# A change to a kernel

A Trainium2 kernel in Tile for eight cores. Each change is traced through the code before it is run; then its result is given, and at the end why.

## The inputs

From the reference program:

~~~python
kernel_name = 'mk_perceiver_d1_seqx_r2_e9bed4'
~~~

The reference program's inputs, by name, type and shape, before any split over the cores:

~~~text
x: bfloat16 [4, 128, 512]
ctx_1024: bfloat16 [4, 2048, 512]
L0_xattn_Wq: bfloat16 [512, 1024]
L0_xattn_bq: bfloat16 [1024]
L0_xattn_Wk: bfloat16 [512, 1024]
L0_xattn_bk: bfloat16 [1024]
L0_xattn_Wv: bfloat16 [512, 1024]
L0_xattn_bv: bfloat16 [1024]
L0_xattn_Wo: bfloat16 [1024, 512]
L0_xattn_bo: bfloat16 [512]
L0_attn_head_mask: bfloat16 [16]
L0_attn_qkv_w: bfloat16 [1536, 512]
L0_attn_qkv_b: bfloat16 [1536]
L0_attn_fc_w: bfloat16 [512, 512]
L0_attn_fc_b: bfloat16 [512]
L0_ffn_sim_matrix: bfloat16 [512, 16]
L0_ffn_gates: bfloat16 [16]
L0_ffn_q_proj: bfloat16 [16, 512, 128]
L0_ffn_k_proj: bfloat16 [16, 512, 128]
L0_ffn_v_proj: bfloat16 [16, 512, 128]
L0_ffn_o_proj: bfloat16 [16, 128, 512]
~~~

## The kernel

This version passes the check below.

~~~python
import numpy as np
from concourse import mybir, bass
from concourse.masks import make_identity
from concourse.replica_groups import get_cc_xor_peer_info
from concourse.kernels.custom_comms.operand import DstId, remote_transfer
BF = mybir.dt.bfloat16
F32 = mybir.dt.float32
I32 = mybir.dt.int32
AF = mybir.ActivationFunctionType
ALU = mybir.AluOpType
AX = mybir.AxisListType
ET = mybir.EngineType
GROUPS = [list(range(8))]
def input_shard_spec():
    b = ("core_a", "core_b")
    return {
        "x": (b, None, None),
        "ctx_1024": (b, None, None),
        "L0_xattn_Wq": (None, "hbm"),
        "L0_xattn_bq": ("hbm",),
        "L0_xattn_Wk": (None, "hbm"),
        "L0_xattn_bk": ("hbm",),
        "L0_xattn_Wv": (None, "hbm"),
        "L0_xattn_bv": ("hbm",),
        "L0_xattn_Wo": ("hbm", None),
        "L0_attn_head_mask": ("hbm",),
        "L0_attn_qkv_w": ("hbm", None),
        "L0_attn_qkv_b": ("hbm",),
        "L0_attn_fc_w": (None, "hbm"),
        "L0_ffn_q_proj": (None, None, "hbm"),
        "L0_ffn_k_proj": (None, None, "hbm"),
        "L0_ffn_v_proj": (None, None, "hbm"),
        "L0_ffn_o_proj": (None, None, "hbm"),
    }
def kernel(tc, ins, outs):
    nc = tc.nc
    V, A, PE, G = nc.vector, nc.scalar, nc.tensor, nc.gpsimd
    x, ctx = ins["x"], ins["ctx_1024"]
    i = {k.replace("L0_", ""): v[(slice(None),) * len(v.shape)] for k, v in ins.items()}
    out = outs[0][:, :, :]
    with tc.sbuf_pool(name="c", bufs=1) as cp, nc.allow_non_contiguous_dma(reason="small bias loads"):
        pools = [cp]
        def T(name, shape, dt=BF):
            return pools[-1].tile(shape, dt, name=name)
        s1 = tc.sbuf_pool(name="s1", bufs=1, side=None)
        s1p = s1.__enter__()
        x_sb = T("x_sb", [128, 512])
        wk = s1p.tile([128, 4, 512], BF, name="wk")
        wq = s1p.tile([128, 4, 512], BF, name="wq")
        wv = s1p.tile([128, 4, 512], BF, name="wv")
        wo = T("wo", [128, 4, 512])
        cT = s1p.tile([128, 4, 2048], BF, name="cT")
        r4 = lambda w: w.rearrange("(c p) n -> p c n", p=128)
        wkr = r4(i["xattn_Wk"])
        nc.sync.dma_start_transpose(out=cT[:, :, 0:512], in_=ctx[0, 0:512, :])
        nc.scalar.dma_start(out=wk[:, :, 0:256], in_=wkr[:, :, 0:256])
        nc.scalar.dma_start(out=x_sb[:], in_=x[0])
        nc.scalar.dma_start(out=wk[:, :, 256:512], in_=wkr[:, :, 256:512])
        nc.scalar.dma_start(out=wq[:], in_=r4(i["xattn_Wq"]))
        nc.scalar.dma_start(out=wv[:], in_=r4(i["xattn_Wv"]))
        for g in range(1, 4):
            nc.sync.dma_start_transpose(out=cT[:, :, g * 512:(g + 1) * 512], in_=ctx[0, g * 512:(g + 1) * 512, :])
        eps5, eps12 = T("eps5", [128, 1], F32), T("eps12", [128, 1], F32)
        V.memset(eps5[:], 1e-5)
        V.memset(eps12[:], 1e-12)
        junk = T("junk", [128, 1], F32)
        zeros = T("zeros", [128, 512])
        V.memset(zeros[:], 0.0)
        one1 = T("one1", [1, 128])
        V.memset(one1[:], 1.0)
        half1 = T("half1", [1, 128])
        V.memset(half1[:], 0.5)
        def rowload(name, ap, n):
            t = T(name + "_r", [1, n])
            G.dma_start(out=t[:], in_=ap.unsqueeze(0))
            return t
        bk_r = rowload("bk", i["xattn_bk"], 512)
        bq_r = rowload("bq", i["xattn_bq"], 512)
        ident = T("ident", [128, 128])
        make_identity(nc, ident[:])
        sim_b = T("sim_b", [128, 4, 16])
        G.dma_start(out=sim_b[:], in_=i["ffn_sim_matrix"].rearrange("(p c) e -> p c e", c=4))
        gat_r = rowload("gat", i["ffn_gates"], 16)
        bvB = s1p.tile([128, 512], BF, name="bvB")
        G.dma_start(out=bvB[:], in_=i["xattn_bv"].unsqueeze(0).to_broadcast([128, 512]))
        qkvb_r = rowload("qkvb", i["attn_qkv_b"], 768)
        hm_r = rowload("hm", i["attn_head_mask"], 8)
        bo_r = rowload("bo", i["xattn_bo"], 512)
        fcb_r = rowload("fcb", i["attn_fc_b"], 512)
        identf = T("identf", [128, 128], F32)
        G.tensor_copy(identf[:], ident[:])
        cmask = T("cmask", [128, 128])
        G.memset(cmask[:], 0.0)
        G.affine_select(out=cmask[:], in_=cmask[:], compare_op=ALU.is_ge, fill=-1e30, base=0,
                        pattern=[[-1, 128]], channel_multiplier=1)
        ones = T("ones", [128, 128], F32)
        G.memset(ones[:], 1.0)
        rep = T("rep", [128, 8], F32)
        BIG = 3e38
        G.memset(rep[:], -BIG)
        simf = T("simf", [128, 4, 16], F32)
        G.tensor_copy(simf[:], sim_b[:])
        sq = T("sq", [128, 4, 16], F32)
        G.tensor_tensor(out=sq[:], in0=simf[:], in1=simf[:], op=ALU.mult)
        qkvb_p = T("qkvb_p", [1, 2, 3, 128])
        for a in range(2):
            G.tensor_copy(qkvb_p[:, a].rearrange("o j (r k) -> o j r k", r=4),
                          qkvb_r[:, a * 384:(a + 1) * 384].rearrange("o (r j k) -> o j r k", r=4, j=3))
        hm_p = T("hm_p", [1, 8, 32])
        G.tensor_copy(hm_p[:], hm_r[:].unsqueeze(2).to_broadcast([1, 8, 32]))
        hmf = hm_p[:].rearrange("o h k -> o (h k)")
        wqkvT = T("wqkvT", [128, 4, 768])
        fcT = T("fcT", [128, 2, 512])
        wqk = T("wqk", [128, 2, 4, 256])
        w5 = wqkvT[:].rearrange("p c (h j k) -> p c h j k", h=8, j=3)
        W3 = [T("w3" + nm, [128, 16, 4, 64]) for nm in ("q", "k", "v")]
        wo3 = T("wo3", [128, 16, 256])
        par = nc.sync.partition_id() % 2
        late = []
        late.append(lambda: nc.sync.dma_start_transpose(out=wqkvT[:], in_=i["attn_qkv_w"][:, :]))
        late.append(lambda: (nc.sync.dma_start(out=wo[:], in_=r4(i["xattn_Wo"])),
                             nc.sync.dma_start_transpose(out=fcT[:], in_=i["attn_fc_w"][:, :])))
        def w3load(j, qt):
            nm = "qkv"[j]
            nc.sync.dma_start(out=W3[j][:, qt * 4:qt * 4 + 4],
                              in_=i[f"ffn_{nm}_proj"][qt * 4:qt * 4 + 4].rearrange("e (p c) h -> p e c h", c=4))
        def woload(hh):
            for own in range(2):
                row0 = par * 64 if own == 0 else 64 - par * 64
                nc.sync.dma_start(out=wo3[64 * own:64 * own + 64, 8 * hh:8 * hh + 8, :],
                                  in_=i["ffn_o_proj"][8 * hh:8 * hh + 8, bass.ds(row0, 64), :].rearrange("e h n -> h e n"))
        for qt in range(0, 4, 2):
            for j in range(2):
                late.append(lambda j=j, qt=qt: (w3load(j, qt), w3load(j, qt + 1)))
        late.append(lambda: (w3load(2, 0), w3load(2, 1)))
        late.append(lambda: (w3load(2, 2), w3load(2, 3), woload(0), woload(1)))
        def rsqrt(dst, src, scale, eps, n=2, V=V):
            nm, sh = dst.tensor.name, list(dst.shape)
            v = T("rv_" + nm, sh, F32)
            h = T("rh_" + nm, sh, F32)
            a = T("ra_" + nm, sh, F32)
            V.tensor_scalar(out=v[:], in0=src, scalar1=scale, scalar2=eps, op0=ALU.mult, op1=ALU.add)
            V.tensor_scalar(out=h[:], in0=src, scalar1=-0.5 * scale, scalar2=-0.5 * eps, op0=ALU.mult, op1=ALU.add)
            V.tensor_scalar(out=dst.bitcast(I32), in0=v[:].bitcast(I32), scalar1=-0.5, scalar2=float(0x5F3759DF),
                            op0=ALU.mult, op1=ALU.add)
            for _ in range(n):
                V.tensor_tensor(out=a[:], in0=dst, in1=dst, op=ALU.mult)
                V.tensor_tensor(out=a[:], in0=a[:], in1=h[:], op=ALU.mult)
                V.tensor_scalar(out=a[:], in0=a[:], scalar1=1.5, scalar2=None, op0=ALU.add)
                V.tensor_tensor(out=dst, in0=a[:], in1=dst, op=ALU.mult)
        def rsqrt1(dst, src, scale, eps, n=2, V=V):
            nm = dst.tensor.name
            v = T("rv_" + nm, [128, 1], F32)
            h = T("rh_" + nm, [128, 1], F32)
            a = T("ra_" + nm, [128, 1], F32)
            V.tensor_scalar(out=v[:], in0=src, scalar1=scale, scalar2=eps, op0=ALU.mult, op1=ALU.add)
            V.tensor_scalar(out=h[:], in0=src, scalar1=-0.5 * scale, scalar2=-0.5 * eps, op0=ALU.mult, op1=ALU.add)
            V.tensor_scalar(out=dst.bitcast(I32), in0=v[:].bitcast(I32), scalar1=-0.5, scalar2=float(0x5F3759DF),
                            op0=ALU.mult, op1=ALU.add)
            for _ in range(n):
                V.scalar_tensor_tensor(out=a[:], in0=dst, scalar=dst, in1=h[:], op0=ALU.mult, op1=ALU.mult)
                V.scalar_tensor_tensor(out=dst, in0=a[:], scalar=1.5, in1=dst, op0=ALU.add, op1=ALU.mult)
        def layernorm(src, dst, act=False):
            st = T(f"st_{dst.tensor.name}", [128, 6], F32)
            mv = T(f"mv_{dst.tensor.name}", [128, 2], F32)
            rs = T(f"rs_{dst.tensor.name}", [128, 1], F32)
            V.bn_stats(out=st[:], in_=src)
            V.bn_aggr(out=mv[:], in_=st[:])
            if act:
                sd = T(f"sd_{dst.tensor.name}", [128, 1], F32)
                A.activation(sd[:], mv[:, 1:2], AF.Sqrt, bias=eps5[:])
                A.activation(junk[:], sd[:], AF.Exp, scale=-1.0)
                V.reciprocal(rs[:], sd[:])
            else:
                rsqrt1(rs[:], mv[:, 1:2], 1.0, 1e-5)
            V.tensor_scalar(out=dst, in0=src, scalar1=mv[:, 0:1], scalar2=rs[:], op0=ALU.subtract, op1=ALU.mult)
            return mv, rs
        r1 = T("r1", [128, 512])
        r2 = T("r2", [128, 512])
        r3 = T("r3", [64, 256])
        r3v = T("r3v", [128, 64])
        fin = T("fin", [128, 8, 256])
        xp = T("xp", [128, 512], F32)
        p1 = T("p1", [128, 512])
        qkvb = T("qkvb", [128, 2, 3], F32)
        hm = T("hm", [128, 2], F32)
        hm2 = T("hm2", [128, 2], F32)
        hmvb = T("hmvb", [128, 2], F32)
        simn = T("simn", [128, 4, 16], F32)
        sn = T("sn", [128, 16], F32)
        sg = T("sg", [128, 16], F32)
        pools.append(s1p)
        bqk = T("bqk", [128, 8], F32)
        KT = T("KT", [128, 4, 2048])
        Vt = T("Vt", [128, 16, 512])
        negM = T("negM", [128, 4, 8], F32)
        lsum = T("lsum", [128, 4, 8], F32)
        QT = T("QT", [128, 4, 128])
        h1 = T("h1", [128, 512])
        h1T = T("h1T", [128, 4, 128])
        PT = [T(f"PTs{n}", [128, 16, 128]) for n in range(8)]
        acc = T("acc", [128, 8, 64], F32)
        accb = T("accb", [128, 8, 64])
        o3 = T("o3", [128, 8, 64])
        wg = T("wg", [128, 4, 8], F32)
        OT = T("OT", [128, 4, 128])
        with tc.psum_pool(name="ps1", bufs=1) as pp:
            def pj(shape=[128, 512], dt=F32):
                return pp.tile(shape, dt, name="pj", tag="pj", bufs=3)
            def evac(dve, out_, in_, bias=None):
                if dve:
                    if bias is None:
                        V.tensor_copy(out_, in_)
                    else:
                        V.tensor_scalar(out=out_, in0=in_, scalar1=bias, scalar2=None, op0=ALU.add)
                else:
                    if bias is None:
                        A.copy(out_, in_)
                    else:
                        A.activation(out_, in_, AF.Identity, bias=bias)
            def ktile(g, m):
                ps = pj()
                for c in range(4):
                    PE.matmul(ps[:], wk[:, c, m * 128:(m + 1) * 128], cT[:, c, g * 512:(g + 1) * 512],
                              start=(c == 0), stop=(c == 3))
                evac(m % 2 == 0, KT[:, m, g * 512:(g + 1) * 512], ps[:], bqk[:, 4 + m:5 + m])
            def vtile(kt, dve=True):
                ps = pj()
                for c in range(4):
                    PE.matmul(ps[:], cT[:, c, kt * 128:(kt + 1) * 128], wv[:, c, :], start=(c == 0), stop=(c == 3))
                evac(dve, Vt[:, kt, :], ps[:])
            def sbank():
                return pp.tile([128, 512], F32, name="s", tag="s", bufs=5)
            def visit(g, hf):
                n = g * 2 + hf
                Pb = s1p.tile([128, 4, 512], BF, name="Pb", tag="Pb", bufs=5)
                ss = []
                for k in range(4):
                    m, r = hf * 2 + k // 2, k % 2
                    s = sbank()
                    PE.matmul(s[:], QT[64 * r:64 * r + 64, m, :], KT[64 * r:64 * r + 64, m, g * 512:(g + 1) * 512],
                              start=True, stop=True)
                    ss.append(s)
                for k in range(4):
                    h = hf * 4 + k
                    V.tensor_reduce(out=negM[:, g, h:h + 1], in_=ss[k][:], axis=AX.X, op=ALU.max, negate=True)
                    A.activation(Pb[:, k, :], ss[k][:], AF.Exp, bias=negM[:, g, h:h + 1], accum_out=lsum[:, g, h:h + 1])
                nc.sync.dma_start_transpose(out=PT[n][:], in_=Pb[:].rearrange("p a b -> p (a b)"))
                late.pop(0)()
            def av(g):
                o = [sbank(), sbank()]
                for h in range(8):
                    for j in range(4):
                        PE.matmul(o[h // 4][:, (h % 4) * 64:(h % 4) * 64 + 64], PT[g * 2 + h // 4][:, (h % 4) * 4 + j, :],
                                  Vt[:, g * 4 + j, h * 64:(h + 1) * 64], start=(j == 0), stop=(j == 3))
                return o
            def wmul(dst, o, g, b):
                V.tensor_tensor(out=dst, in0=o[b][:, 0:256].rearrange("p (h d) -> p h d", d=64),
                                in1=wg[:, g, 4 * b:4 * b + 4].unsqueeze(2).to_broadcast([128, 4, 64]), op=ALU.mult)
            def merge(g, o):
                for b in range(2):
                    hs = slice(4 * b, 4 * b + 4)
                    tmp = s1p.tile([128, 4, 64], F32, name="otmp", tag="otmp", bufs=3)
                    wmul(tmp[:], o, g, b)
                    prev = bvB[:].rearrange("p (h d) -> p h d", d=64) if g == 0 else acc
                    G.tensor_tensor(out=(accb if g == 2 else acc)[:, hs, :], in0=prev[:, hs, :], in1=tmp[:], op=ALU.add)
            def qtrans():
                pt = pj([128, 512], BF)
                for c in range(4):
                    PE.transpose(pt[:, c * 128:(c + 1) * 128], h1[:, c * 128:(c + 1) * 128], ident[:])
                V.tensor_copy(h1T[:].rearrange("p a b -> p (a b)"), pt[:])
            def qproj():
                ps = pj()
                for m in range(4):
                    for c in range(4):
                        PE.matmul(ps[:, m * 128:(m + 1) * 128], wq[:, c, m * 128:(m + 1) * 128], h1T[:, c, :],
                                  start=(c == 0), stop=(c == 3))
                for m in range(4):
                    V.tensor_scalar(out=QT[:, m, :], in0=ps[:, m * 128:(m + 1) * 128], scalar1=bqk[:, m:m + 1],
                                    scalar2=0.125, op0=ALU.add, op1=ALU.mult)
            def col(ps, k, row):
                PE.matmul(ps[:, k:k + 1], row, one1[:, 0:1], start=True, stop=True)
            K, VV, S = ktile, vtile, visit
            with tc.manual_schedule(engines={ET.PE, ET.SP}):
                ps = pj()
                for _ in range(10):
                    PE.matmul(ps[:], zeros[:, 0:128], zeros[:], start=True, stop=True)
                layernorm(x_sb[:], h1[:])
                ps0 = [pj(), pj()]
                for m in range(2):
                    for c in range(4):
                        PE.matmul(ps0[m][:], wk[:, c, m * 128:(m + 1) * 128], cT[:, c, 0:512], start=(c == 0), stop=(c == 3))
                ps = pj()
                for m in range(4):
                    col(ps, m, bq_r[:, m * 128:(m + 1) * 128])
                    col(ps, 4 + m, bk_r[:, m * 128:(m + 1) * 128])
                V.tensor_copy(bqk[:], ps[:, 0:8])
                for m in range(2):
                    evac(m == 0, KT[:, m, 0:512], ps0[m][:], bqk[:, 4 + m:5 + m])
                K(0, 2); K(0, 3); qtrans(); VV(0); qproj(); VV(1); S(0, 0)
                K(1, 0); K(1, 1); S(0, 1)
                ps = pj()
                PE.matmul(ps[:, 0:16], one1[:], gat_r[:], start=True, stop=True)
                A.activation(sg[:], ps[:, 0:16], AF.Exp, scale=-1.0)
                K(1, 2); K(1, 3); VV(2); S(1, 0)
                K(2, 0); K(2, 1); VV(3); S(1, 1)
                K(2, 2); K(2, 3); VV(4); S(2, 0)
                K(3, 0); K(3, 1); VV(5); S(2, 1)
                K(3, 2); K(3, 3); VV(6); S(3, 0)
                VV(7); VV(8, False); S(3, 1)
                nm = T("nm", [128, 8], F32)
                V.tensor_reduce(out=nm[:], in_=negM[:].rearrange("p g h -> p h g"), axis=AX.X, op=ALU.min)
                V.tensor_tensor(out=wg[:], in0=nm[:].unsqueeze(1).to_broadcast([128, 4, 8]), in1=negM[:], op=ALU.subtract)
                A.activation(wg[:], wg[:], AF.Exp)
                lw = T("lw", [128, 4, 8], F32)
                V.tensor_tensor(out=lw[:], in0=wg[:], in1=lsum[:], op=ALU.mult)
                rsum = T("rsum", [128, 8], F32)
                V.tensor_reduce(out=rsum[:], in_=lw[:].rearrange("p g h -> p h g"), axis=AX.X, op=ALU.add)
                V.reciprocal(rsum[:], rsum[:])
                V.tensor_tensor(out=wg[:], in0=wg[:], in1=rsum[:].unsqueeze(1).to_broadcast([128, 4, 8]), op=ALU.mult)
                VV(9); VV(10, False)
                merge(0, av(0))
                VV(11); VV(12, False)
                merge(1, av(1))
                VV(13); VV(14, False)
                merge(2, av(2))
                pv2 = [pj(), pj()]
                for b in range(2):
                    for c in range(4):
                        PE.matmul(pv2[b][:, 0:256], cT[:, c, 15 * 128:16 * 128], wv[:, c, 256 * b:256 * b + 256],
                                  start=(c == 0), stop=(c == 3))
                    evac(b == 0, Vt[:, 15, 256 * b:256 * b + 256], pv2[b][:, 0:256])
                for j in range(2):
                    G.tensor_copy(wqk[:, j].rearrange("p c (h k) -> p c h k", h=8), w5[:, :, :, j, :])
                pw = [sbank(), sbank()]
                for b in range(2):
                    n0 = 256 * b
                    PE.matmul(pw[b][:, 0:256], half1[:], bo_r[:, n0:n0 + 256], start=True, stop=False)
                o = av(3)
                pt = [pj(), pj()]
                for b in range(2):
                    wmul(o3[:, 4 * b:4 * b + 4, :], o, 3, b)
                for b in range(2):
                    for c in range(2):
                        for q, src_ in enumerate((accb, o3)):
                            PE.matmul(pt[b][:, c * 128:(c + 1) * 128],
                                      src_[:, 4 * b + 2 * c:4 * b + 2 * c + 2, :].rearrange("p h d -> p (h d)"), ident[:],
                                      start=(q == 0), stop=(q == 1))
                    evac(b == 1, OT[:, 2 * b:2 * b + 2, :].rearrange("p a b -> p (a b)"), pt[b][:, 0:256])
                for ch in range(2):
                    for b in range(2):
                        n0 = 256 * b
                        for c in range(2 * ch, 2 * ch + 2):
                            PE.matmul(pw[b][:, 0:256], OT[:, c, :], wo[:, c, n0:n0 + 256], start=False, stop=(c == 3))
                for b in range(2):
                    A.copy(p1[:, 256 * b:256 * b + 256], pw[b][:, 0:256])
                for b in range(2):
                    n0 = 256 * b
                    V.tensor_tensor(out=xp[:, n0:n0 + 256], in0=pw[b][:, 0:256], in1=x_sb[:, n0:n0 + 256], op=ALU.add)
        pools.pop()
        s1.__exit__(None, None, None)
        with tc.sbuf_pool(name="tl", bufs=1, reuse_waits="tile") as tl, \
                tc.psum_pool(name="ps2", bufs=1, reuse_waits="tile") as pp, \
                tc.manual_schedule(engines={ET.PE}), \
                tc.collective(replica_groups=GROUPS, shared_outs=[r1[:], r2[:], r3[:], r3v[:], fin[:]], sems=6) as cc:
            pools.append(tl)
            def pt1(shape=[128, 512], dt=F32):
                return pp.tile(shape, dt, name="t", tag="t", bufs=7)
            dm = pp.tile([128, 512], F32, name="dm")
            def warm(n, cols=512):
                for _ in range(n):
                    PE.matmul(dm[:, 0:cols], zeros[:, 0:128], zeros[:, 0:cols], start=True, stop=True)
            def pair_send(k, pairs):
                n = len(pairs)
                for arm in tc.SwitchCoreId([ET.Pool], n=512):
                    pi = get_cc_xor_peer_info(arm.logical, 1, node_id_4=arm.node_id_4)
                    bits = [q for q in range(16) if pi.peer_dma_mask >> q & 1]
                    tot = len(bits)
                    masks = [sum(1 << q for q in bits[p * len(bits) // n:(p + 1) * len(bits) // n]) for p in range(n)]
                    cc.remote_dma_fused([remote_transfer(
                        dst_ids=[DstId(rid=pi.peer_routing_id, pnc=pi.peer_pid)], dma_engine_mask=mask,
                        remote_sem=cc.sems[k].sem, src=src, dst=dst) for mask, (dst, src) in zip(masks, pairs)])
                cc.wait_inc(cc.sems[k], tot, acquire=[d for d, _ in pairs])
            pair_send(0, [(r1[:], p1[:])])
            x1 = T("x1", [128, 512], F32)
            V.tensor_tensor(out=x1[:], in0=xp[:], in1=r1[:], op=ALU.add)
            ps = pt1()
            for a in range(2):
                for j in range(3):
                    PE.matmul(ps[:, a * 3 + j:a * 3 + j + 1], qkvb_p[:, a, j, :], one1[:, 0:1], start=True, stop=True)
                PE.matmul(ps[:, 6 + a:7 + a], hmf[:, a * 128:(a + 1) * 128], one1[:, 0:1], start=True, stop=True)
            for c in range(4):
                PE.matmul(ps[:, 16:32], ones[:], sq[:, c, :], start=(c == 0), stop=(c == 3))
            A.copy(qkvb[:].rearrange("p a j -> p (a j)"), ps[:, 0:6])
            A.copy(hm[:], ps[:, 6:8])
            A.copy(sn[:], ps[:, 16:32])
            A.activation(sn[:], sn[:], AF.Sqrt, bias=eps12[:])
            warm(7)
            G.tensor_tensor(out=hm2[:], in0=hm[:], in1=hm[:], op=ALU.mult)
            G.tensor_scalar(out=hm2[:], in0=hm2[:], scalar1=float(1.0 / np.sqrt(32.0)), scalar2=None, op0=ALU.mult)
            G.tensor_tensor(out=hmvb[:], in0=hm[:], in1=qkvb[:, :, 2], op=ALU.mult)
            rsn = T("rsn", [128, 16], F32)
            V.reciprocal(rsn[:], sn[:])
            G.tensor_tensor(out=simn[:], in0=simf[:], in1=rsn[:].unsqueeze(1).to_broadcast([128, 4, 16]), op=ALU.mult)
            simH, simL = T("simH", [128, 4, 16]), T("simL", [128, 4, 16])
            G.tensor_copy(simH[:], simn[:])
            G.tensor_tensor(out=simL[:], in0=simn[:], in1=simH[:], op=ALU.subtract)
            G.tensor_scalar(out=sg[:], in0=sg[:], scalar1=1.0, scalar2=None, op0=ALU.add)
            h2 = T("h2", [128, 512])
            layernorm(x1[:], h2[:], act=True)
            h2T = T("h2T", [128, 4, 128])
            pt = pt1([128, 512], BF)
            for c in range(4):
                PE.transpose(pt[:, c * 128:(c + 1) * 128], h2[:, c * 128:(c + 1) * 128], ident[:])
            V.tensor_copy(h2T[:].rearrange("p a b -> p (a b)"), pt[:])
            warm(1)
            qT2 = T("qT2", [128, 2, 128])
            kT2 = T("kT2", [128, 2, 128])
            v2 = T("v2", [128, 8, 33])
            G.memset(v2[:, :, 32:33], 1.0)
            for a in range(2):
                for j, dst in ((0, qT2), (1, kT2)):
                    ps = pt1()
                    for c in range(4):
                        PE.matmul(ps[:, 0:128], wqk[:, j, c, a * 128:(a + 1) * 128], h2T[:, c, :], start=(c == 0), stop=(c == 3))
                    if j == 0:
                        V.tensor_scalar(out=dst[:, a, :], in0=ps[:, 0:128], scalar1=qkvb[:, a, 0:1], scalar2=hm2[:, a:a + 1],
                                        op0=ALU.add, op1=ALU.mult)
                    else:
                        A.activation(dst[:, a, :], ps[:, 0:128], AF.Identity, bias=qkvb[:, a, 1:2])
            negm2 = T("negm2", [128, 2, 4], F32)
            P2 = T("P2", [128, 2, 4, 128])
            PT2 = T("PT2", [128, 2, 4, 128])
            rs2 = T("rs2", [128, 2, 4], F32)
            o2n = T("o2n", [128, 2, 128], F32)
            o2T = T("o2T", [128, 2, 128])
            def scores(a):
                ss = [pt1() for _ in range(4)]
                for r in range(4):
                    PE.matmul(ss[r][:, 0:128], qT2[32 * r:32 * r + 32, a, :], kT2[32 * r:32 * r + 32, a, :],
                              start=True, stop=True, tile_position=(32 * r, 0))
                for r in range(4):
                    V.tensor_reduce(out=negm2[:, a, r:r + 1], in_=ss[r][:, 0:128], axis=AX.X, op=ALU.max, negate=True)
                    A.activation(P2[:, a, r, :], ss[r][:, 0:128], AF.Exp, bias=negm2[:, a, r:r + 1])
            def ptrans(a, b):
                pt = pt1([128, 512], BF)
                for r in range(2):
                    PE.transpose(pt[:, r * 128:r * 128 + 128], P2[:, a, 2 * b + r, :], ident[:])
                (A.copy if a + b == 2 else V.tensor_copy)(PT2[:, a, 2 * b:2 * b + 2, :].rearrange("p r k -> p (r k)"),
                                                          pt[:, 0:256])
            def av2(a):
                o2 = pt1()
                for r in range(4):
                    PE.matmul(o2[:, r * 33:r * 33 + 33], PT2[:, a, r, :], v2[:, a * 4 + r, :], start=True, stop=True)
                o2v = o2[:, 0:132].rearrange("p (h d) -> p h d", d=33)
                V.reciprocal(rs2[:, a, :], o2v[:, :, 32])
                V.tensor_tensor(out=o2n[:, a, :].rearrange("p (h d) -> p h d", h=4), in0=o2v[:, :, 0:32],
                                in1=rs2[:, a, :].unsqueeze(2).to_broadcast([128, 4, 32]), op=ALU.mult)
            def otrans(a):
                pt = pt1()
                PE.transpose(pt[:, 0:128], o2n[:, a, :], identf[:])
                if a == 0:
                    A.activation(o2T[:, a, :], pt[:, 0:128], AF.Identity, bias=hmvb[:, a:a + 1], scale=hm[:, a:a + 1])
                else:
                    V.tensor_scalar(out=o2T[:, a, :], in0=pt[:, 0:128], scalar1=hm[:, a:a + 1], scalar2=hmvb[:, a:a + 1],
                                    op0=ALU.mult, op1=ALU.add)
            scores(0)
            psv = pt1()
            for c in range(4):
                PE.matmul(psv[:, 0:256], h2T[:, c, :], w5[:, c, :, 2, :], start=(c == 0), stop=(c == 3))
            scores(1)
            ps = [pt1(), pt1()]
            V.tensor_copy(v2[:, :, 0:32], psv[:, 0:256].rearrange("p (h d) -> p h d", h=8))
            for b in range(2):
                PE.matmul(ps[b][:, 0:256], half1[:], fcb_r[:, 256 * b:256 * b + 256], start=True, stop=False)
            warm(3)
            ptrans(0, 0)
            ptrans(0, 1)
            warm(1)
            ptrans(1, 0)
            ptrans(1, 1)
            av2(0)
            warm(1)
            av2(1)
            warm(1)
            otrans(0)
            warm(1)
            otrans(1)
            for a in range(2):
                for b in range(2):
                    PE.matmul(ps[b][:, 0:256], o2T[:, a, :], fcT[:, a, 256 * b:256 * b + 256], start=False, stop=(a == 1))
            p2 = T("p2", [128, 512])
            A.copy(p2[:, 0:256], ps[0][:, 0:256])
            V.tensor_copy(p2[:, 256:512], ps[1][:, 0:256])
            warm(6)
            pair_send(1, [(r2[:], p2[:])])
            x2 = T("x2", [128, 512], F32)
            for b in range(2):
                V.tensor_tensor(out=xp[:, 256 * b:256 * b + 256], in0=x1[:, 256 * b:256 * b + 256], in1=ps[b][:, 0:256], op=ALU.add)
            s2 = T("s2", [128, 1], F32)
            V.scalar_tensor_tensor(out=x2[:], in0=xp[:], scalar=0.0, in1=r2[:], op0=ALU.add, op1=ALU.add, accum_out=s2[:])
            h3 = T("h3", [128, 4, 128], F32)
            V.tensor_scalar(out=h3[:], in0=x2[:].rearrange("t (p c) -> t c p", c=4), scalar1=512.0, scalar2=s2[:],
                            op0=ALU.mult, op1=ALU.subtract)
            st3 = T("st3", [128, 6], F32)
            mv3 = T("mv3", [128, 2], F32)
            V.bn_stats(out=st3[:], in_=x2[:])
            V.bn_aggr(out=mv3[:], in_=st3[:])
            x2h = T("x2h", [128, 256], F32)
            gpar = nc.gpsimd.partition_id() % 2
            G.tensor_copy(x2h[:], x2[:, bass.ds(gpar * 256, 256)])
            h3T = T("h3T", [128, 4, 128])
            h3L = T("h3L", [128, 4, 128])
            pt = [pt1(), pt1()]
            for c in range(4):
                PE.transpose(pt[c // 2][:, (c % 2) * 128:(c % 2) * 128 + 128], h3[:, c, :], identf[:])
            cp3 = lambda eng, dst, b: eng(dst[:, 2 * b:2 * b + 2, :].rearrange("p a b -> p (a b)"), pt[b][:, 0:256])
            cp3(V.tensor_copy, h3T, 0)
            cp3(A.copy, h3T, 1)
            for b in range(2):
                hv = h3T[:, 2 * b:2 * b + 2, :].rearrange("p a b -> p (a b)")
                V.tensor_tensor(out=h3L[:, 2 * b:2 * b + 2, :].rearrange("p a b -> p (a b)"), in0=pt[b][:, 0:256], in1=hv,
                                op=ALU.subtract)
            warm(1)
            V5 = 512.0 * 512.0
            rn = T("rn", [128, 1], F32)
            rsqrt1(rn[:], mv3[:, 1:2], (512.0 + 1e-12) * V5, 1e-17 * V5)
            rs = T("rs", [128, 1], F32)
            rsqrt1(rs[:], mv3[:, 1:2], V5, 1e-5 * V5)
            irs = T("irs", [128, 1], F32)
            V.reciprocal(irs[:], rs[:])
            V.reciprocal(sg[:], sg[:])
            Yqk = T("Yqk", [128, 16, 128])
            Yv = T("Yv", [128, 16, 64])
            psl = pt1()
            def ybank(j, eh, eng):
                ps = pt1()
                for c in range(4):
                    PE.matmul(ps[:], h3T[:, c, :], W3[j][:, eh * 8:eh * 8 + 8, c, :], start=(c == 0), stop=(c == 3))
                dst = Yv[:, eh * 8:eh * 8 + 8, :] if j == 2 else Yqk[:, eh * 8:eh * 8 + 8, 64 * j:64 * j + 64]
                eng(dst, ps[:].rearrange("p (e h) -> p e h", h=64))
            ybank(0, 0, A.copy)
            for q, (l_, r_) in enumerate(((h3T, simH), (h3T, simL), (h3L, simH))):
                for c in range(4):
                    PE.matmul(psl[:, 0:16], l_[:, c, :], r_[:, c, :], start=(q + c == 0), stop=(q == 2 and c == 3))
            ybank(1, 0, A.copy)
            ybank(0, 1, A.copy)
            ybank(1, 1, A.copy)
            L = T("L", [128, 16], F32)
            V.scalar_tensor_tensor(out=L[:], in0=psl[:, 0:16], scalar=rn[:], in1=sg[:], op0=ALU.mult, op1=ALU.subtract)
            m8 = T("m8", [128, 8], F32)
            V.max(out=m8[:], in_=L[:])
            V.tensor_copy(rep[:, 0:2], m8[:, 0:2])
            L2 = T("L2", [128, 16], F32)
            ngm = T("ngm", [128, 1], F32)
            V.tensor_scalar(out=ngm[:], in0=m8[:, 0:1], scalar1=0.0, scalar2=-1.0, op0=ALU.max, op1=ALU.mult)
            gt = T("gt", [128, 16], F32)
            V.tensor_scalar(out=gt[:], in0=L[:], scalar1=0.0, scalar2=None, op0=ALU.max)
            ex = T("ex", [128, 16], F32)
            A.activation(ex[:], gt[:], AF.Exp, bias=ngm[:])
            V.match_replace(out=L2[:], in_to_replace=rep[:], in_values=L[:], imm_value=BIG)
            fb = T("fb", [128, 16], F32)
            inact = T("inact", [128, 1], F32)
            V.tensor_scalar(out=inact[:], in0=m8[:, 0:1], scalar1=0.0, scalar2=None, op0=ALU.is_le)
            V.tensor_scalar(out=fb[:], in0=L2[:], scalar1=BIG, scalar2=inact[:], op0=ALU.is_equal, op1=ALU.mult)
            msk = T("msk", [128, 16], F32)
            V.scalar_tensor_tensor(out=msk[:], in0=L[:], scalar=0.0, in1=fb[:], op0=ALU.is_gt, op1=ALU.add)
            ssum = T("ssum", [128, 1], F32)
            V.tensor_tensor(out=ex[:], in0=ex[:], in1=msk[:], op=ALU.mult)
            V.tensor_reduce(out=ssum[:], in_=ex[:], axis=AX.X, op=ALU.add)
            rw = T("rw", [128, 16], F32)
            V.reciprocal(ssum[:], ssum[:])
            V.tensor_scalar(out=rw[:], in0=ex[:], scalar1=ssum[:], scalar2=rs[:], op0=ALU.mult, op1=ALU.mult)
            diag = T("diag", [128, 16, 128])
            for e in range(16):
                (G if e % 5 == 4 else V).tensor_scalar(out=diag[:, e, :], in0=ident[:], scalar1=rw[:, e:e + 1], scalar2=None,
                                                      op0=ALU.mult)
            ybank(2, 0, A.copy)
            ybank(2, 1, V.tensor_copy)
            qk3 = T("qk3", [64, 256])
            v3 = T("v3", [128, 64])
            pqk, pv = pt1(), pt1()
            for e in range(16):
                PE.matmul(pqk[:, 0:128], Yqk[:, e, :], diag[:, e, :], start=(e == 0), stop=(e == 15))
            A.mul(qk3[:, 0:128], pqk[0:64, 0:128], float(1.0 / np.sqrt(128.0)))
            A.copy(qk3[:, 128:256], pqk[64:128, 0:128])
            for e in range(16):
                PE.matmul(pv[:, 0:64], diag[:, e, :], Yv[:, e, :], start=(e == 0), stop=(e == 15))
            V.tensor_copy(v3[:], pv[:, 0:64])
            pair_send(2, [(r3[:], qk3[:]), (r3v[:], v3[:])])
            warm(4)
            pss = pt1()
            PE.matmul(pss[:, 0:128], ident[:], cmask[:], start=True, stop=False)
            PE.matmul(pss[:, 0:128], qk3[:, 0:128], qk3[:, 128:256], start=False, stop=False)
            PE.matmul(pss[:, 0:128], r3[:, 0:128], r3[:, 128:256], start=False, stop=True)
            warm(2)
            negm3 = T("negm3", [128, 1], F32)
            V.tensor_reduce(out=negm3[:], in_=pss[:, 0:128], axis=AX.X, op=ALU.max, negate=True)
            P3 = T("P3", [128, 128])
            sum3 = T("sum3", [128, 1], F32)
            A.activation(P3[:], pss[:, 0:128], AF.Exp, bias=negm3[:], accum_out=sum3[:])
            V.reciprocal(sum3[:], sum3[:])
            pt = pt1([128, 512], BF)
            PE.transpose(pt[:, 0:128], P3[:], ident[:])
            warm(1)
            PT3 = T("PT3", [128, 128])
            V.tensor_copy(PT3[:], pt[:, 0:128])
            pao = pt1()
            PE.matmul(pao[:, 0:64], PT3[:], v3[:], start=True, stop=True)
            PE.matmul(pao[:, 64:128], PT3[:], r3v[:], start=True, stop=True)
            warm(1)
            ao = T("ao", [128, 128])
            V.tensor_scalar(out=ao[:], in0=pao[:, 0:128], scalar1=sum3[:], scalar2=irs[:], op0=ALU.mult,
                            op1=ALU.mult)
            Z = T("Z", [128, 16, 128])
            cols = [(0, 128), (128, 192), (192, 256)]
            pf = [T(f"pf{q}", [128, n1 - n0]) for q, (n0, n1) in enumerate(cols)]
            po = [pt1() for _ in cols]
            def zpiece(e0, e1, eng):
                pz = pt1()
                n = (e1 - e0) * 128
                PE.matmul(pz[:, 0:n], ao[:], diag[:, e0:e1, :], start=True, stop=True)
                eng(Z[:, e0:e1, :].rearrange("p a t -> p (a t)"), pz[:, 0:n])
            def oproj(q, e0, e1):
                n0, n1 = cols[q]
                for e in range(e0, e1):
                    PE.matmul(po[q][:, 0:n1 - n0], Z[:, e, :], wo3[:, e, n0:n1], start=(e == 0), stop=(e == 15))
            zpiece(0, 2, A.copy)
            zpiece(2, 4, V.tensor_copy)
            zpiece(4, 8, A.copy)
            zpiece(8, 12, V.tensor_copy)
            oproj(0, 0, 4)
            zpiece(12, 16, A.copy)
            oproj(0, 4, 16)
            incs = []
            for q, (n0, n1) in enumerate(cols):
                if q > 0:
                    oproj(q, 0, 16)
                V.tensor_tensor(out=pf[q][:], in0=po[q][:, 0:n1 - n0], in1=x2h[:, n0:n1], op=ALU.add)
                incs.append(cc.remote_dma_broadcast_einops(fin[:, :, n0:n1], pf[q][:], remote_sem=cc.sems[3 + q],
                                                           repeat="R p f -> S p R f"))
            for q, (n0, n1) in enumerate(cols):
                cc.wait_inc(cc.sems[3 + q], incs[q], acquire=[fin[:, :, n0:n1]])
            nc.sync.dma_start(out=out.rearrange("b t (two f) -> t b two f", two=2),
                              in_=fin[:].rearrange("p (b two) f -> p b two f", two=2))
~~~

## The check

Each version is built for the chip and then run in the instruction-level simulator with its race detector on. The run must end, and the outputs must be finite and agree with the reference within bounds. A version can fail by a data race, a semaphore race, a deadlock, NaN or inf, wrong values, a read of memory that it has not written, or a refusal by the build. The simulator fills memory that was never written with NaN and refuses most reads of bytes that still belong to an earlier tile. Tile gives a tile its slot at its first write; tiles of one tag take their slots in the order in which the code first writes them, while other ready work may be reordered; a deadlock over slots is found when the kernel is built.

## Change 1, to the kernel above

~~~diff
--- before.py
+++ after.py
@@ -38,7 +38,8 @@
     x, ctx = ins["x"], ins["ctx_1024"]
     i = {k.replace("L0_", ""): v[(slice(None),) * len(v.shape)] for k, v in ins.items()}
     out = outs[0][:, :, :]
-    with tc.sbuf_pool(name="c", bufs=1) as cp, nc.allow_non_contiguous_dma(reason="small bias loads"):
+    with tc.sbuf_pool(name="c", bufs=1) as cp, tc.psum_pool(name="psA", bufs=1) as pa, \
+            nc.allow_non_contiguous_dma(reason="small bias loads"):
         pools = [cp]
         def T(name, shape, dt=BF):
             return pools[-1].tile(shape, dt, name=name)
@@ -175,12 +176,14 @@
                 rsqrt1(rs[:], mv[:, 1:2], 1.0, 1e-5)
             V.tensor_scalar(out=dst, in0=src, scalar1=mv[:, 0:1], scalar2=rs[:], op0=ALU.subtract, op1=ALU.mult)
             return mv, rs
+        perm = lambda ap, b: ap.rearrange("t (p c) -> t c p", c=4)[:, 2 * b:2 * b + 2, :]
+        fold = lambda ap: ap[:, 0:256].rearrange("t (c p) -> t c p", c=2)
         r1 = T("r1", [128, 512])
-        r2 = T("r2", [128, 512])
+        r2 = T("r2", [128, 514])
         r3 = T("r3", [64, 256])
         r3v = T("r3v", [128, 64])
+        OT = T("OT", [128, 4, 128])
         fin = T("fin", [128, 8, 256])
-        xp = T("xp", [128, 512], F32)
         p1 = T("p1", [128, 512])
         qkvb = T("qkvb", [128, 2, 3], F32)
         hm = T("hm", [128, 2], F32)
@@ -203,7 +206,6 @@
         accb = T("accb", [128, 8, 64])
         o3 = T("o3", [128, 8, 64])
         wg = T("wg", [128, 4, 8], F32)
-        OT = T("OT", [128, 4, 128])
         with tc.psum_pool(name="ps1", bufs=1) as pp:
             def pj(shape=[128, 512], dt=F32):
                 return pp.tile(shape, dt, name="pj", tag="pj", bufs=3)
@@ -229,8 +231,12 @@
                 for c in range(4):
                     PE.matmul(ps[:], cT[:, c, kt * 128:(kt + 1) * 128], wv[:, c, :], start=(c == 0), stop=(c == 3))
                 evac(dve, Vt[:, kt, :], ps[:])
-            def sbank():
-                return pp.tile([128, 512], F32, name="s", tag="s", bufs=5)
+            turn = [0]
+            def sbank(which=None):
+                if which is None:
+                    which = turn[0] % 5 < 2
+                    turn[0] += 1
+                return (pa if which else pp).tile([128, 512], F32, name="s", tag="s", bufs=2 if which else 3)
             def visit(g, hf):
                 n = g * 2 + hf
                 Pb = s1p.tile([128, 4, 512], BF, name="Pb", tag="Pb", bufs=5)
@@ -322,41 +328,51 @@
                 merge(0, av(0))
                 VV(11); VV(12, False)
                 merge(1, av(1))
-                VV(13); VV(14, False)
-                merge(2, av(2))
+                VV(13)
+                def av1(g, o, h, c0):
+                    for j in range(4):
+                        PE.matmul(o[:, c0:c0 + 64], PT[g * 2 + h // 4][:, (h % 4) * 4 + j, :],
+                                  Vt[:, g * 4 + j, h * 64:(h + 1) * 64], start=(j == 0), stop=(j == 3))
+                o2_ = [sbank(False), sbank(False)]
+                for h in range(4):
+                    av1(2, o2_[0], h, 64 * h)
+                VV(14, False)
                 pv2 = [pj(), pj()]
-                for b in range(2):
+                for b, (n0, n1) in enumerate(((0, 384), (384, 512))):
                     for c in range(4):
-                        PE.matmul(pv2[b][:, 0:256], cT[:, c, 15 * 128:16 * 128], wv[:, c, 256 * b:256 * b + 256],
+                        PE.matmul(pv2[b][:, 0:n1 - n0], cT[:, c, 15 * 128:16 * 128], wv[:, c, n0:n1],
                                   start=(c == 0), stop=(c == 3))
-                    evac(b == 0, Vt[:, 15, 256 * b:256 * b + 256], pv2[b][:, 0:256])
+                    evac(b == 0, Vt[:, 15, n0:n1], pv2[b][:, 0:n1 - n0])
+                for h in range(4, 8):
+                    av1(2, o2_[1], h, 64 * (h - 4))
+                merge(2, o2_)
                 for j in range(2):
                     G.tensor_copy(wqk[:, j].rearrange("p c (h k) -> p c h k", h=8), w5[:, :, :, j, :])
-                pw = [sbank(), sbank()]
+                pw = [sbank(True), sbank(True)]
                 for b in range(2):
-                    n0 = 256 * b
-                    PE.matmul(pw[b][:, 0:256], half1[:], bo_r[:, n0:n0 + 256], start=True, stop=False)
-                o = av(3)
-                pt = [pj(), pj()]
-                for b in range(2):
-                    wmul(o3[:, 4 * b:4 * b + 4, :], o, 3, b)
-                for b in range(2):
-                    for c in range(2):
-                        for q, src_ in enumerate((accb, o3)):
-                            PE.matmul(pt[b][:, c * 128:(c + 1) * 128],
-                                      src_[:, 4 * b + 2 * c:4 * b + 2 * c + 2, :].rearrange("p h d -> p (h d)"), ident[:],
-                                      start=(q == 0), stop=(q == 1))
-                    evac(b == 1, OT[:, 2 * b:2 * b + 2, :].rearrange("p a b -> p (a b)"), pt[b][:, 0:256])
-                for ch in range(2):
+                    PE.matmul(pw[b][:, 0:256], half1[:], perm(bo_r[:], b), start=True, stop=False)
+                parts = ((0, 4), (4, 6), (6, 8))
+                o = [sbank(False) for _ in parts]
+                for q, (h0, h1_) in enumerate(parts):
+                    for h in range(h0, h1_):
+                        av1(3, o[q], h, 64 * (h - h0))
+                for q, (h0, h1_) in enumerate(parts):
+                    V.tensor_tensor(out=o3[:, h0:h1_, :], in0=o[q][:, 0:64 * (h1_ - h0)].rearrange("p (h d) -> p h d", d=64),
+                                    in1=wg[:, 3, h0:h1_].unsqueeze(2).to_broadcast([128, h1_ - h0, 64]), op=ALU.mult)
+                pt = [pj() for _ in parts]
+                for q, (h0, h1_) in enumerate(parts):
+                    for c in range(h0 // 2, h1_ // 2):
+                        for k, src_ in enumerate((accb, o3)):
+                            PE.matmul(pt[q][:, (c - h0 // 2) * 128:(c - h0 // 2 + 1) * 128],
+                                      src_[:, 2 * c:2 * c + 2, :].rearrange("p h d -> p (h d)"), ident[:],
+                                      start=(k == 0), stop=(k == 1))
+                    evac(q == 1, OT[:, h0 // 2:h1_ // 2, :].rearrange("p a b -> p (a b)"), pt[q][:, 0:64 * (h1_ - h0)])
+                for q, (h0, h1_) in enumerate(parts):
                     for b in range(2):
-                        n0 = 256 * b
-                        for c in range(2 * ch, 2 * ch + 2):
-                            PE.matmul(pw[b][:, 0:256], OT[:, c, :], wo[:, c, n0:n0 + 256], start=False, stop=(c == 3))
-                for b in range(2):
-                    A.copy(p1[:, 256 * b:256 * b + 256], pw[b][:, 0:256])
-                for b in range(2):
-                    n0 = 256 * b
-                    V.tensor_tensor(out=xp[:, n0:n0 + 256], in0=pw[b][:, 0:256], in1=x_sb[:, n0:n0 + 256], op=ALU.add)
+                        for c in range(h0 // 2, h1_ // 2):
+                            PE.matmul(pw[b][:, 0:256], OT[:, c, :], perm(wo[:, c, :], b), start=False, stop=(c == 3))
+                A.copy(p1[:, 0:256], pw[0][:, 0:256])
+                V.tensor_copy(p1[:, 256:512], pw[1][:, 0:256])
         pools.pop()
         s1.__exit__(None, None, None)
         with tc.sbuf_pool(name="tl", bufs=1, reuse_waits="tile") as tl, \
@@ -365,7 +381,7 @@
                 tc.collective(replica_groups=GROUPS, shared_outs=[r1[:], r2[:], r3[:], r3v[:], fin[:]], sems=6) as cc:
             pools.append(tl)
             def pt1(shape=[128, 512], dt=F32):
-                return pp.tile(shape, dt, name="t", tag="t", bufs=7)
+                return pp.tile(shape, dt, name="t", tag="t", bufs=5)
             dm = pp.tile([128, 512], F32, name="dm")
             def warm(n, cols=512):
                 for _ in range(n):
@@ -382,8 +398,14 @@
                         remote_sem=cc.sems[k].sem, src=src, dst=dst) for mask, (dst, src) in zip(masks, pairs)])
                 cc.wait_inc(cc.sems[k], tot, acquire=[d for d, _ in pairs])
             pair_send(0, [(r1[:], p1[:])])
-            x1 = T("x1", [128, 512], F32)
-            V.tensor_tensor(out=x1[:], in0=xp[:], in1=r1[:], op=ALU.add)
+            def x1sum(bank, b):
+                PE.matmul(bank[:, 0:256], half1[:], perm(bo_r[:], b), start=True, stop=False)
+                for c in range(4):
+                    PE.matmul(bank[:, 0:256], OT[:, c, :], perm(wo[:, c, :], b), start=False, stop=False)
+                PE.matmul(bank[:, 0:256], ident[:], perm(x_sb[:], b), start=False, stop=False)
+            px = [pt1(), pt1()]
+            for b in range(2):
+                x1sum(px[b], b)
             ps = pt1()
             for a in range(2):
                 for j in range(3):
@@ -395,7 +417,14 @@
             A.copy(hm[:], ps[:, 6:8])
             A.copy(sn[:], ps[:, 16:32])
             A.activation(sn[:], sn[:], AF.Sqrt, bias=eps12[:])
-            warm(7)
+            warm(1)
+            for b in range(2):
+                PE.matmul(px[b][:, 0:256], ident[:], r1[:, 256 * b:256 * b + 256], start=False, stop=True)
+            px2 = [pa.tile([128, 512], F32, name="s", tag="s", bufs=2) for _ in range(2)]
+            for b in range(2):
+                x1sum(px2[b], b)
+                PE.matmul(px2[b][:, 0:256], ident[:], r1[:, 256 * b:256 * b + 256], start=False, stop=False)
+            warm(1)
             G.tensor_tensor(out=hm2[:], in0=hm[:], in1=hm[:], op=ALU.mult)
             G.tensor_scalar(out=hm2[:], in0=hm2[:], scalar1=float(1.0 / np.sqrt(32.0)), scalar2=None, op0=ALU.mult)
             G.tensor_tensor(out=hmvb[:], in0=hm[:], in1=qkvb[:, :, 2], op=ALU.mult)
@@ -407,7 +436,22 @@
             G.tensor_tensor(out=simL[:], in0=simn[:], in1=simH[:], op=ALU.subtract)
             G.tensor_scalar(out=sg[:], in0=sg[:], scalar1=1.0, scalar2=None, op0=ALU.add)
             h2 = T("h2", [128, 512])
-            layernorm(x1[:], h2[:], act=True)
+            st2 = T("st2", [128, 2, 6], F32)
+            mv2 = T("mv2", [128, 2], F32)
+            for b in range(2):
+                V.bn_stats(out=st2[:, b, :], in_=px[b][:, 0:256])
+            V.bn_aggr(out=mv2[:], in_=st2[:].rearrange("p a b -> p (a b)"))
+            nmean = T("nmean", [128, 1], F32)
+            V.tensor_scalar(out=nmean[:], in0=mv2[:, 0:1], scalar1=-1.0, scalar2=None, op0=ALU.mult)
+            rs_2 = T("rs_2", [128, 1], F32)
+            A.activation(rs_2[:], mv2[:, 1:2], AF.Sqrt, bias=eps5[:])
+            hc1 = T("hc1", [128, 256], F32)
+            A.activation(hc1[:], px[1][:, 0:256], AF.Identity, bias=nmean[:])
+            V.reciprocal(rs_2[:], rs_2[:])
+            V.tensor_scalar(out=perm(h2[:], 0), in0=fold(px[0]), scalar1=mv2[:, 0:1], scalar2=rs_2[:], op0=ALU.subtract,
+                            op1=ALU.mult)
+            A.mul(perm(h2[:], 1), fold(hc1), rs_2[:])
+            A.activation(junk[:], h2[:, 511:512], AF.Exp, scale=0.0)
             h2T = T("h2T", [128, 4, 128])
             pt = pt1([128, 512], BF)
             for c in range(4):
@@ -468,47 +512,56 @@
             psv = pt1()
             for c in range(4):
                 PE.matmul(psv[:, 0:256], h2T[:, c, :], w5[:, c, :, 2, :], start=(c == 0), stop=(c == 3))
+            V.tensor_copy(v2[:, :, 0:32], psv[:, 0:256].rearrange("p (h d) -> p h d", h=8))
             scores(1)
-            ps = [pt1(), pt1()]
-            V.tensor_copy(v2[:, :, 0:32], psv[:, 0:256].rearrange("p (h d) -> p h d", h=8))
-            for b in range(2):
-                PE.matmul(ps[b][:, 0:256], half1[:], fcb_r[:, 256 * b:256 * b + 256], start=True, stop=False)
-            warm(3)
             ptrans(0, 0)
             ptrans(0, 1)
+            av2(0)
             warm(1)
             ptrans(1, 0)
             ptrans(1, 1)
-            av2(0)
             warm(1)
             av2(1)
-            warm(1)
             otrans(0)
-            warm(1)
+            ps = [pt1(), pt1()]
+            for b in range(2):
+                PE.matmul(ps[b][:, 0:256], half1[:], perm(fcb_r[:], b), start=True, stop=False)
+            for b in range(2):
+                PE.matmul(ps[b][:, 0:256], o2T[:, 0, :], perm(fcT[:, 0, :], b), start=False, stop=False)
             otrans(1)
-            for a in range(2):
-                for b in range(2):
-                    PE.matmul(ps[b][:, 0:256], o2T[:, a, :], fcT[:, a, 256 * b:256 * b + 256], start=False, stop=(a == 1))
-            p2 = T("p2", [128, 512])
-            A.copy(p2[:, 0:256], ps[0][:, 0:256])
-            V.tensor_copy(p2[:, 256:512], ps[1][:, 0:256])
-            warm(6)
+            for b in range(2):
+                PE.matmul(ps[b][:, 0:256], o2T[:, 1, :], perm(fcT[:, 1, :], b), start=False, stop=True)
+            p2 = T("p2", [128, 514])
+            sums = lambda t, b: t[:, 512 + b:513 + b]
+            with nc.allow_low_precision(reason="row sums travel with the bf16 rows they sum"):
+                A.activation(p2[:, 0:256], ps[0][:, 0:256], AF.Copy, accum_out=sums(p2, 0))
+                V.scalar_tensor_tensor(out=p2[:, 256:512], in0=ps[1][:, 0:256], scalar=1.0, in1=zeros[:, 0:256], op0=ALU.mult,
+                                       op1=ALU.add, accum_out=sums(p2, 1))
+            for b in range(2):
+                PE.matmul(px2[b][:, 0:256], half1[:], perm(fcb_r[:], b), start=False, stop=False)
+                for a in range(2):
+                    PE.matmul(px2[b][:, 0:256], o2T[:, a, :], perm(fcT[:, a, :], b), start=False, stop=False)
+            warm(3)
             pair_send(1, [(r2[:], p2[:])])
-            x2 = T("x2", [128, 512], F32)
-            for b in range(2):
-                V.tensor_tensor(out=xp[:, 256 * b:256 * b + 256], in0=x1[:, 256 * b:256 * b + 256], in1=ps[b][:, 0:256], op=ALU.add)
-            s2 = T("s2", [128, 1], F32)
-            V.scalar_tensor_tensor(out=x2[:], in0=xp[:], scalar=0.0, in1=r2[:], op0=ALU.add, op1=ALU.add, accum_out=s2[:])
+            nsum = T("nsum", [128, 1], F32)
+            V.scalar_tensor_tensor(out=nsum[:], in0=mv2[:, 0:1], scalar=-512.0, in1=sums(p2, 0), op0=ALU.mult, op1=ALU.subtract)
+            V.tensor_tensor(out=nsum[:], in0=nsum[:], in1=sums(p2, 1), op=ALU.subtract)
+            for b in range(2):
+                PE.matmul(px2[b][:, 0:256], ident[:], r2[:, 256 * b:256 * b + 256], start=False, stop=True)
+            V.scalar_tensor_tensor(out=nsum[:], in0=nsum[:], scalar=sums(r2, 0), in1=sums(r2, 1), op0=ALU.subtract,
+                                   op1=ALU.subtract)
             h3 = T("h3", [128, 4, 128], F32)
-            V.tensor_scalar(out=h3[:], in0=x2[:].rearrange("t (p c) -> t c p", c=4), scalar1=512.0, scalar2=s2[:],
-                            op0=ALU.mult, op1=ALU.subtract)
-            st3 = T("st3", [128, 6], F32)
+            V.tensor_scalar(out=h3[:, 0:2, :], in0=fold(px2[0]), scalar1=512.0, scalar2=nsum[:], op0=ALU.mult, op1=ALU.add)
+            A.activation(h3[:, 2:4, :], fold(px2[1]), AF.Identity, bias=nsum[:], scale=512.0)
+            st3 = T("st3", [128, 2, 6], F32)
             mv3 = T("mv3", [128, 2], F32)
-            V.bn_stats(out=st3[:], in_=x2[:])
-            V.bn_aggr(out=mv3[:], in_=st3[:])
+            for b in range(2):
+                V.bn_stats(out=st3[:, b, :], in_=px2[b][:, 0:256])
+            V.bn_aggr(out=mv3[:], in_=st3[:].rearrange("p a b -> p (a b)"))
             x2h = T("x2h", [128, 256], F32)
             gpar = nc.gpsimd.partition_id() % 2
-            G.tensor_copy(x2h[:], x2[:, bass.ds(gpar * 256, 256)])
+            G.tensor_scalar(out=x2h[:].rearrange("t (p c) -> t c p", c=4), in0=h3[:, :, bass.ds(gpar * 64, 64)],
+                            scalar1=nsum[:], scalar2=1.0 / 512.0, op0=ALU.subtract, op1=ALU.mult)
             h3T = T("h3T", [128, 4, 128])
             h3L = T("h3L", [128, 4, 128])
             pt = [pt1(), pt1()]
~~~

### Trace

1. The diff, hunk by hunk.
- New outer PSUM pool `pa` ("psA"). `OT` moves from `s1p` to `cp`, `r2` grows to [128,514], and `xp` goes.
- Lambdas `perm` and `fold` are added.
- `sbank` splits tag "s": 2 slots in `pa`, 3 in `pp`.
- End of stage one: `av(2)` is split by heads around `VV(14)` and `pv2` (384+128 columns); `av(3)` runs in three parts; `pw` and `p1` hold permuted columns.
- Tail: tag "t" goes from 7 to 5 slots. x1 is built by matmuls in `px` and again in `px2` (from `pa`). The layernorm is written out.
- Attention tail is reordered, `p2` has 514 columns with row sums, `nsum` replaces `s2`, and `h3`, `mv3`, `x2h` are rebuilt.

2. Do the PSUM banks fit? Stage one: `pa` 2 + "pj" 3 + "s" 3 = 8. Tail: `pa` 2 + "t" 5 + `dm` 1 = 8. Both equal the eight banks per partition.

3. Can `sbank` rotation deadlock? Eight visits take turns 0–31 and av(0), av(1) take 32–35. Turn % 5 < 2 selects `pa`, so any four consecutive turns hold at most two `pa` and three `pp` tiles. Visit 0 takes T,T,F,F; visit 1 (turns 4–7) F,T,T,F; the last visit (28–31) F,F,T,T. Turns 32–34 are F and 35 is T. All are released by `tensor_reduce`/Exp or by `wmul`, none of which needs a later PE instruction. Then `o2_` takes two F slots, and `pw` two T slots after `merge(1)` frees turn 35's bank. `o` takes three F slots, at least one of which waits for `merge(2, o2_)`; `merge(2, o2_)` needs only matmuls earlier in the code. The order closes.

4. Are the head parts indexed correctly? `av1(2, o2_[1], h, 64 * (h - 4))` matches `wmul`'s `o[b][:, 0:256]`. For g=3 the parts give columns 0–255, 0–127, 0–127. `pt[q]` gets (c - h0 // 2) blocks, and `OT[:, h0 // 2:h1_ // 2, :]` gives c = 0–1, 2, 3. The evacuation widths are 256, 128, 128. `Vt` 12–14 come from VV, 15 from `pv2`; both column ranges together make 512. Three `pj` tiles fit three slots, the first waiting on evacuations already issued.

5. Two groups in `pt[0]`: each c finishes its k-pair before the next `start=True`. That start clears bits, not data, as the Trainium skill says on the zero region, so c=0's sums survive. `pw[b]` has one start (the `half1` matmul) and accumulates until c==3, with no other start in that bank.

6. Is the permuted layout consistent? `perm(ap, b)` is [.,2,128] with element (c,p) = feature 4p+c, stride 4. A 3-D moving operand into a 256-column output is the form of `w5[:, c, :, 2, :]`. `p1` columns are permuted, so `r1` is too, and `ident` × `r1` adds like to like. x1 = half bo + OT·wo + x + peer's half: the same sum as before. `h2` is written through `perm(h2[:], b)`, so its natural layout returns; `h2T` is unaffected.

7. Are the moved reads live? `OT` is created before `pools.append(s1p)`, so it outlives `s1.__exit__`. `wo`, `bo_r`, `x_sb`, `fcb_r` and `fcT` are in `cp`. `x1`, `x2`, `xp` and `s2` have no remaining reader in the code after the diff. SBUF: `cp` trades 2048 bytes of `xp` for 1024 of `OT`, and the tail drops `x1` and `x2` for `hc1` and small tiles; no growth.

8. PE order against the exchange. `px` is started and left open, `ps` is in a third slot, and the r1 matmuls follow `pair_send(0)`, whose wait acquires `r1`. `p1` depends only on earlier PE work. `px2` needs `pw`'s slots, freed by the two `p1` copies. The r2 matmuls come after `pair_send(1)`, whose source `p2` depends on `ps`, stopped earlier. No cycle between cores: each sends before needing its peer's data.

9. Five "t" slots. First writes: px0, px1, ps, pt, then q/k tiles; the sixth needs a freed slot, such as px0's, released by `bn_stats` and the `h2` write, which precede `h2T`. scores(0) takes four and `psv` a fifth; scores(1) waits for Exp and the `v2` copy, now printed before it. Later `ps[0:2]` stays open while `otrans(1)` takes one: three held. Router: `pt` pair, then Y bank, `psl`, Y bank: five; later ones need the `pt` pair read into `h3T`/`h3L`, or a Y copy by ScalarE, neither waiting on later PE work. End: pz ×4, po0, then pz takes a slot freed by a Z copy; po1 and po2 likewise. At most three `po` live with two left over. No deadlock.

10. Statistics. `st2` and `st3` hold two six-value records of 256 elements; `bn_aggr` gets 12 columns, equal counts. `rs_2` is Sqrt(var+eps), then reciprocal. `hc1` = x1 − mean for half 1, then `A.mul` by `rs_2`. Does `A.mul` accept a [128,1] operand? The Trainium skill gives ScalarE a per-partition pointer scale; the helper's signature is not printed.

11. Is `nsum` right? −512·mean − p2₀ − p2₁ − r2₀ − r2₁ = −Σx2. `h3` = 512·x2 + nsum, the former value. `x2h` = (h3 − nsum)/512 = x2, on p range gpar·64..+64, i.e. features gpar·256 + 4p + c, matching the output view of [128,4,64]. The sums are bf16: error about 2⁻⁹ of a row sum, divided by 512 in the mean, well below the bf16 rounding already in `r2`'s rows. `px2` holds x1 + half fcb + own product + r2: complete, with one start and a stop on r2.

12. Operand legality. The `p2` VectorE op reads one PSUM and one SBUF tensor. `scalar=sums(r2, 0)` is a bf16 pointer scalar, which the Trainium skill allows at its own dtype. GpSimd's `x2h` reads SBUF only. The bf16 accumulator outputs stand inside `nc.allow_low_precision`. Columns 512 and 513 have separate writers with disjoint bytes in SBUF, where the whole-word PSUM rule does not apply.

13. Races. `r2[:]` as acquired covers columns 512–513, so the `sums(r2, …)` reads wait. Bank sharing between VectorE and ScalarE on `px[1]` and `px2[1]` is serialised by Tile. The 1028-byte row of the remote copy is even-element aligned; no printed limit is broken.

14. Weighing: no certain fault was found. The riskiest new access is the row sums in `p2`/`r2` with bf16 accumulator outputs, closed by `allow_low_precision` and by `acquire=[d for d, _ in pairs]` over all of `r2`. What remains open is an unprinted builder check on those accumulators or on `A.mul`. The forecast is a pass.

Verdict before the run: it passes the check (chance of passing: 80 in 100).

### Result

The version passed the check.

## Why change 1 passed

A near version produced NaN or inf:

~~~text
concourse.bass_interp.WorkerFailure: Worker process crashed during simulation: 1 (exit code 1), 5 (exit code 1), 6 (exit code 1)
Worker 1 raised bass_rust.NonfiniteError: p2_1579 has 2 nan elements, 0.0030281007751937986%
(The other workers' errors are in this exception's `raised`, and on stderr.)
~~~

From that version to this one:

~~~diff
--- before.py
+++ after.py
@@ -180,5 +180,5 @@
         fold = lambda ap: ap[:, 0:256].rearrange("t (c p) -> t c p", c=2)
         r1 = T("r1", [128, 512])
-        r2 = T("r2", [128, 516])
+        r2 = T("r2", [128, 514])
         r3 = T("r3", [64, 256])
         r3v = T("r3v", [128, 64])
@@ -400,5 +400,5 @@
             pair_send(0, [(r1[:], p1[:])])
             def x1sum(bank, b):
-                PE.matmul(bank[:, 0:256], one1[:], perm(bo_r[:], b), start=True, stop=False)
+                PE.matmul(bank[:, 0:256], half1[:], perm(bo_r[:], b), start=True, stop=False)
                 for c in range(4):
                     PE.matmul(bank[:, 0:256], OT[:, c, :], perm(wo[:, c, :], b), start=False, stop=False)
@@ -532,11 +532,12 @@
             for b in range(2):
                 PE.matmul(ps[b][:, 0:256], o2T[:, 1, :], perm(fcT[:, 1, :], b), start=False, stop=True)
-            p2 = T("p2", [128, 516])
-            sums = lambda t, b: t[:, 512 + 2 * b:514 + 2 * b].bitcast(F32)
-            A.activation(p2[:, 0:256], ps[0][:, 0:256], AF.Copy, accum_out=sums(p2, 0))
-            V.scalar_tensor_tensor(out=p2[:, 256:512], in0=ps[1][:, 0:256], scalar=1.0, in1=zeros[:, 0:256], op0=ALU.mult,
-                                   op1=ALU.add, accum_out=sums(p2, 1))
-            for b in range(2):
-                PE.matmul(px2[b][:, 0:256], one1[:], perm(fcb_r[:], b), start=False, stop=False)
+            p2 = T("p2", [128, 514])
+            sums = lambda t, b: t[:, 512 + b:513 + b]
+            with nc.allow_low_precision(reason="row sums travel with the bf16 rows they sum"):
+                A.activation(p2[:, 0:256], ps[0][:, 0:256], AF.Copy, accum_out=sums(p2, 0))
+                V.scalar_tensor_tensor(out=p2[:, 256:512], in0=ps[1][:, 0:256], scalar=1.0, in1=zeros[:, 0:256], op0=ALU.mult,
+                                       op1=ALU.add, accum_out=sums(p2, 1))
+            for b in range(2):
+                PE.matmul(px2[b][:, 0:256], half1[:], perm(fcb_r[:], b), start=False, stop=False)
                 for a in range(2):
                     PE.matmul(px2[b][:, 0:256], o2T[:, a, :], perm(fcT[:, a, :], b), start=False, stop=False)
~~~

The easiest place to break was the row sums that travel inside the bf16 tile `p2`. The line that keeps it right is `sums = lambda t, b: t[:, 512 + b:513 + b]`, used under `nc.allow_low_precision`: each sum is one bf16 element, so every element of `p2` is a real number.

The near version wrote them as fp32 through `t[:, 512 + 2 * b:514 + 2 * b].bitcast(F32)`. Half of each fp32 is then a bf16 element of arbitrary mantissa bits. The message reports 2 NaN elements, 0.0030281 %: 2 / (128 × 516 = 66048) is that figure. There are 256 such halves, and 254 of 65536 bit patterns are bf16 NaN, so about one per core is expected. The denominator 66048 counts bf16 elements, so the check read `p2` as bf16; the message does not name the instruction. That the elements of `p2` were judged as bf16 here comes from the message. The same bytes read back as fp32 need not be wrong; no run on a chip is printed.

The near version holds a second fault, hidden by the first and present twice: `one1[:]` with `bo_r` in `x1sum`, where the peer's `r1` already carries half of `bo_r`, and, in the hunk of the sums, `one1[:]` with `fcb_r` in `px2`. The peer's `r2` likewise carries half of `fcb_r`, so each total would be 1.5 times the bias; `half1[:]` gives one.

The trace in hindsight. The forecast was right. Step 12 decided it, with step 11: the sums are bf16 elements, legal as a pointer scalar at their own dtype and allowed as accumulator outputs, and `nsum` is −Σx2. Step 14 named this access as the riskiest. No step that the verdict rests on proved to be false. Step 9 names one wait too many: `scores(1)` needs four slots, which the Exps of `scores(0)` free, so it need not wait for the `v2` copy. The recount agrees: turn 35 is a `pa` slot, both stages use eight banks, a `p2` row is 1028 bytes, and `OT` costs 1024 bytes against 2048 for `xp`. Steps 10 and 14 rested on the unprinted signature of `A.mul` and on the builder's accumulator check; the pass settles both for the simulator. The trace did not say why fp32 sums in the same tile would fail.

To carry over. When values of a wider dtype are packed by `bitcast` into a narrower float tile, check whether the halves are finite as elements of that tile, since the simulator's check can report them as NaN. When a partial sum is formed on both cores, count each bias's weight over both.
